# A change to a kernel

A Trainium2 kernel in raw Bass. Each change is traced through the code before it is run; then its result is given, and at the end why.

## The inputs

From the reference program:

~~~python
kernel_name = 'mk_xattn_ffn_d2_seqx_r4_8f97bb'
~~~

The reference program's inputs, by name, type and shape:

~~~text
x: float32 [32, 128, 256]
ctx_1024: float32 [32, 128, 256]
itok_BxS2_0_31: int32 [32, 128]
mask_BxS2_ff1: float32 [32, 128]
L0_xattn_Wq: float32 [256, 256]
L0_xattn_bq: float32 [256]
L0_xattn_Wk: float32 [256, 256]
L0_xattn_bk: float32 [256]
L0_xattn_Wv: float32 [256, 256]
L0_xattn_bv: float32 [256]
L0_xattn_Wo: float32 [256, 256]
L0_xattn_bo: float32 [256]
L0_ffn_router_w: float32 [8, 256]
L0_ffn_w1: float32 [8, 1024, 256]
L0_ffn_w2: float32 [8, 256, 1024]
L0_ffn_expert_scale: float32 [8]
L1_xattn_Wq_c: float32 [256, 256]
L1_xattn_bq_c: float32 [256]
L1_xattn_Wk_s: float32 [256, 256]
L1_xattn_bk_s: float32 [256]
L1_xattn_Wv_s: float32 [256, 256]
L1_xattn_bv_s: float32 [256]
L1_xattn_Wq_s: float32 [256, 256]
L1_xattn_bq_s: float32 [256]
L1_xattn_Wk_c: float32 [256, 256]
L1_xattn_bk_c: float32 [256]
L1_xattn_Wv_c: float32 [256, 256]
L1_xattn_bv_c: float32 [256]
L1_xattn_Wg: float32 [256, 512]
L1_xattn_bg: float32 [256]
L1_ffn_Wg: float32 [256, 8]
L1_ffn_bg: float32 [8]
L1_ffn_W1: float32 [8, 256, 1024]
L1_ffn_W2: float32 [8, 256, 1024]
L1_ffn_W3: float32 [8, 1024, 256]
~~~

## The kernel

This version passes the check below. Parts that the changes do not touch are left out, as marked.

~~~python
from contextlib import ExitStack
import concourse.bass as bass
import concourse.mybir as mybir
ALU = mybir.AluOpType
ACT = mybir.ActivationFunctionType
AX = mybir.AxisListType
F32, F16, I32, U32 = mybir.dt.float32, mybir.dt.float16, mybir.dt.int32, mybir.dt.uint32
P = 128
NB = 32
D = 256
DC = D // P
HEADS, HD = 16, 16
GH = 4
NG = HEADS // GH
E = 8
# ... lines 16 to 34 left out
def build(nc, a, out):
    with ExitStack() as ctx:
# ... lines 37 to 39 left out
        def region(at, size):
            end = [map_begin + at, map_begin + at + size]
# ... lines 42 to 98 left out
        cum = sb("cum", [P, E])
# ... lines 100 to 142 left out
        def first_attention():
# ... lines 144 to 154 left out
            RB = 2
# ... lines 156 to 183 left out
            RG = 4
            gtop, gidx, gidxf = sa("gtop", [P, RG, 8]), sa("gidx", [P, RG, 8], U32), sa("gidxf", [P, RG * 2])
            gd8, ge8 = sa("gd8", [P, RG, 8]), sa("ge8", [P, RG, 8])
            ghot, gjunk = sa("ghot", [P, RG * 2, E]), sa("gjunk", [P, RG * 2, E])
            ghots16 = sa("ghots16", [P, RG, E], F16)
            gcum, gat = sa("gcum", [P, RG, E]), sa("gat", [P, RG, E])
            gslot, gsidx = sa("gslot", [P, RG * 2]), sa("gsidx", [P, 4, RG * 2], U32)
            gz, gsec = sa("gz", [P, 3, RG]), sa("gsec", [P, RG])
            gw, ges = sa("gw", [P, RG, 2]), sa("ges", [P, RG * 2])
# ... lines 193 to 217 left out
            cnt_done, cnt_read, slot_steps, slot_ready = (psem(n) for n in ("cnt_done", "cnt_read", "slot_steps", "slot_ready"))
            d8_ready, e8_ready, prob_ready, sec_ready, w_steps, w_ready = (psem(n) for n in (
                "d8_ready", "e8_ready", "prob_ready", "sec_ready", "w_steps", "w_ready"))
            GROUPS = [(b, RG) for b in range(0, NB - 2 * RG, RG)] + [(b, 2) for b in range(NB - 2 * RG, NB, 2)]
            group_of = {}
            for g, (first, n) in enumerate(GROUPS):
                for j in range(n):
                    group_of[first + j] = (g, j, n)
            def inside(b):
                return 0 <= b < NB
            def last_of(b):
                if not inside(b):
                    return None
                g, j, n = group_of[b]
                return g if j == n - 1 else None
            def scattered(g, p):
                return sum(32 * GROUPS[i][1] for i in range(g + 1) if i % 4 == p)
            def nth(b):
                return 16 * (b // 2 + 1)
            def a_sync(sp):
# ... lines 238 to 286 left out
                for d, at in ((xs[0], T), (xs[1], T)):
                    sp.dma_start(d[at:at + 1, :], zrow[0:1, :]).then_inc(s_const, 16)
# ... lines 289 to 308 left out
            def a_pool(pool):
# ... lines 310 to 374 left out
                def scatter(b, k):
                    g, j, n = group_of[b]
                    if j == 0 and k == 0:
                        pool.wait_ge(slot_ready, g + 1)
                    at = 2 * j + k
                    pool.indirect_dma_start(ids[0], bass.IndirectOffsetOnAxis(ap=gsidx[:, g % 4, at:at + 1], axis=0),
                                            pairs[:, b, :], None, bounds_check=bound, oob_is_err=False).then_inc(scat[g % 4], 16)
                def scattered_at(b, k):
                    g, j, n = group_of[b]
                    if n == RG and b < NB - 3 * RG:
                        return b + RG + 4
                    if b < NB - 6:
                        return NB - 4 + (2 * (b - NB + 3 * RG) + k) // 3
                    return min(b + 6, NB + 4)
                turn = {}
                for b in range(NB):
                    for k in range(2):
                        turn.setdefault(scattered_at(b, k), []).append((b, k))
# ... lines 393 to 403 left out
                for b in range(NB + 5):
# ... lines 405 to 407 left out
                    for c in turn.get(b, ())[0:1]:
                        scatter(*c)
                    add_bias(b - 1)
                    for c in turn.get(b, ())[1:-1]:
                        scatter(*c)
                    norm1(b + 4)
                    for c in turn.get(b, ())[1:][-1:]:
                        scatter(*c)
                for p in range(4):
                    pool.wait_ge(scat[p], scattered(len(GROUPS) - 1, p))
            def a_act(act):
# ... lines 419 to 524 left out
                def expert_exp(g):
                    n = GROUPS[g][1]
# ... lines 527 to 530 left out
                def second_exp(g):
                    n = GROUPS[g][1]
                    act.wait_ge(prob_ready, g + 1)
                    if due(g):
                        act.wait_ge(w_ready, g)
                    act.activation(gsec[:, 0:n], gz[:, 2, 0:n], ACT.Exp).then_inc(sec_ready, 1)
                for b in range(-3, NB + 7):
# ... lines 538 to 553 left out
                    if last_of(b - 3) is not None:
                        expert_exp(last_of(b - 3))
                    if last_of(b - 4) is not None:
                        second_exp(last_of(b - 4))
            def a_pe(pe):
# ... lines 559 to 564 left out
                def penalty(b, r, n):
                    seg = slice(b % RB * P, (b % RB + 1) * P)
                    first, second = (code[32 * r:32 * r + n, (b // RB) % 2, i, seg] for i in range(2))
                    pe.matmul(psum[:, SB + r, :].rearrange("p (j k) -> p j k", j=HB), first, rows(second, HB), start=True, stop=False)
                def scores(b):
                    if inside(b):
                        p = b % 2
                        pe.wait_ge(q_ready, b + 1)
                        pe.wait_ge(k_ready, b + 1)
                        pe.wait_ge(code_ld[(b // RB) % 2], 16 * NR * (b // (2 * RB) + 1))
                        for r in range(NR):
                            if due(b):
                                pe.wait_ge(exp_done[r], b)
                            penalty(b, r, NC)
                        for c in range(DC):
                            for e in range(2):
                                for r in range(NR):
                                    g = slice(32 * r, 32 * r + 32)
                                    j = 2 * c + e
                                    i = pe.matmul(psum[:, SB + r, j * P:(j + 1) * P], qeo[g, p, c, e, :], kT[g, p, c, :],
                                                  start=False, stop=(j == HB - 1))
                                    if j == HB - 1:
                                        i.then_inc(s_done[r], 1)
# ... lines 588 to 638 left out
                def transpose_x(b):
                    if inside(b):
                        pe.wait_ge(xn_ready, b + 1)
                        if due(b):
                            pe.wait_ge(q_ready, b)
                        for c in range(DC):
                            i = pe.transpose(psum[:, 0, c * P:(c + 1) * P], xn[:, c * P:(c + 1) * P], ident[:, :])
                        i.then_inc(xt_done, 1)
# ... lines 647 to 656 left out
                def project_kv(b):
                    if inside(b):
# ... lines 659 to 667 left out
                        if last_of(b - 6) is not None:
                            pe.wait_ge(cnt_read, last_of(b - 6) + 1)
# ... lines 670 to 688 left out
                def transpose_x1(b):
                    if inside(b):
# ... lines 691 to 694 left out
                        else:
                            pe.wait_ge(top_done, b)
                            if last_of(b - 2) is not None:
                                pe.wait_ge(cnt_read, last_of(b - 2) + 1)
# ... lines 699 to 709 left out
                def count(g, b):
                    n = GROUPS[g][1]
# ... lines 712 to 716 left out
                    cum, tot = 264, 264 + RG * E
                    pe.matmul(psum[:, 1, cum:cum + n * E], tri16[:, :], ghots16[:, 0:n, :].rearrange("p j e -> p (j e)"), start=True, stop=(n == 1))
                    for j in range(n - 1):
                        o = psum[:, 1, cum + (j + 1) * E:cum + n * E].rearrange("p (j e) -> p j e", e=E)
                        pe.matmul(o, ones16[:, :], rows(ghots16[:, j, :], n - 1 - j), start=False, stop=(j == n - 2))
                    for j in range(n):
                        i = pe.matmul(psum[:, 1, tot:tot + E], ones16[:, :], ghots16[:, j, :], start=(j == 0), stop=(j == n - 1))
# ... lines 724 to 730 left out
                for b in range(-3, NB + 6):
                    scores(b)
# ... lines 733 to 737 left out
                    if last_of(b - 4) is not None:
                        count(last_of(b - 4), b - 3)
# ... lines 740 to 748 left out
            def a_dve(dve, tables):
# ... lines 750 to 844 left out
                def hots(g):
                    first, n = GROUPS[g]
                    dve.wait_ge(top_done, first + n)
# ... lines 848 to 858 left out
                def slots_out(g):
                    first, n = GROUPS[g]
                    cum, tot = 264, 264 + RG * E
                    dve.wait_ge(cnt_done, g + 1)
                    if due(g):
                        dve.wait_ge(slot_ready, g)
                        dve.wait_ge(w_ready, g)
                        dve.wait_ge(cnt_read, g)
                    dve.tensor_tensor(gcum[:, 0:n, :], psum[:, 1, cum:cum + n * E].rearrange("p (j e) -> p j e", e=E), rows(carry[:, :], n),
                                      ALU.add).then_inc(slot_steps, 1)
                    dve.wait_ge(slot_steps, 4 * g + 1)
                    dve.tensor_tensor(carry[:, :], psum[:, 1, tot:tot + E], carry[:, :], ALU.add).then_inc(cnt_read, 1)
                    dve.tensor_tensor(gat[:, 0:n, :], gcum[:, 0:n, :], rows(regions[:, 0, :], n), ALU.add).then_inc(slot_steps, 1)
                    dve.wait_ge(slot_steps, 4 * g + 2)
                    dve.tensor_tensor(gjunk[:, 0:2 * n, :].rearrange("p (j k) e -> p j k e", k=2), ghot[:, 0:2 * n, :].rearrange("p (j k) e -> p j k e", k=2),
                                      gat[:, 0:n, :].unsqueeze(2).to_broadcast([P, n, 2, E]), ALU.mult).then_inc(slot_steps, 1)
                    dve.wait_ge(slot_steps, 4 * g + 3)
                    dve.tensor_reduce(gslot[:, 0:2 * n], gjunk[:, 0:2 * n, :], AX.X, ALU.add).then_inc(slot_steps, 1)
                    dve.wait_ge(slot_steps, 4 * g + 4)
                    if due(g - 3):
                        dve.wait_ge(scat[g % 4], scattered(g - 4, g % 4))
                    dve.tensor_copy(slots[:, first:first + n, :].rearrange("p j k -> p (j k)"), gslot[:, 0:2 * n])
                    dve.tensor_copy(gsidx[:, g % 4, 0:2 * n], gslot[:, 0:2 * n]).then_inc(slot_ready, 1)
                def probability(g):
                    first, n = GROUPS[g]
# ... lines 884 to 894 left out
                def weights_out(g):
                    first, n = GROUPS[g]
# ... lines 897 to 908 left out
                    dve.tensor_tensor(routew[:, first:first + n, :].rearrange("p j k -> p (j k)"), ges[:, 0:2 * n],
# ... lines 910 to 934 left out
                for b in range(-3, NB + 7):
# ... lines 936 to 938 left out
                    if last_of(b - 4) is not None:
                        slots_out(last_of(b - 4))
                        if last_of(b - 4) == len(GROUPS) - 1:
                            tables(dve)
                    combine(b - 1)
                    if last_of(b - 5) is not None:
                        weights_out(last_of(b - 5))
                    if last_of(b - 3) is not None:
                        hots(last_of(b - 3))
# ... lines 948 to 950 left out
                    if last_of(b - 4) is not None:
                        probability(last_of(b - 4))
                    if b >= 0:
                        stats1(b + 4)
            def clear(pool):
                pool.wait_ge(w_ready, len(GROUPS))
# ... lines 957 to 964 left out
        def first_experts():
# ... lines 966 to 1026 left out
            def tables(dve):
# ... lines 1028 to 1033 left out
                for s in (1, 2, 4):
# ... lines 1035 to 1037 left out
                    src, dst = dst, (bend2 if dst is bend else bend)
                assert src is bend
# ... lines 1040 to 1136 left out
            def b_pe(pe, fold):
                pe.wait_ge(t_ready, 1)
                expert = {}
                def weights(e, c, part, at, n):
                    return arena[:, bass.ds(e * (CH0 * 2 * F) + (c * 2 + part) * F + at, n)]
# ... lines 1142 to 1173 left out
                def transpose_x(j):
                    if inside(j):
                        p = j % NT
                        sp.wait_ge(xlo_ready, j + 1)
                        if due(j - NT + 1):
                            sp.wait_ge(up_done, 2 * (j - NT + 1))
                        sp.dma_start_transpose(xT[:, p, :, :, :].rearrange("p h c t -> p (h c) t"),
                                               x16[:, p, :, :].rearrange("p h d -> p (h d)")).then_inc(xT_ld[p], 16)
# ... lines 1182 to 1202 left out
        def second_attention():
# ... lines 1204 to 1232 left out
            res = sa("res", [P, DC, P])
            RG, NS = 4, 5
            gtop, gidx, gidxf = sa("gtop", [P, RG, 8]), sa("gidx", [P, RG, 8], U32), sa("gidxf", [P, RG * 2])
            gd, ge, gz = sa("gd", [P, RG]), sa("ge", [P, RG]), sa("gz", [P, RG])
            ghot, gjunk = sa("ghot", [P, RG * 2, E]), sa("gjunk", [P, RG * 2, E])
            ghots16 = sa("ghots16", [P, RG, E], F16)
            gcum, gat = sa("gcum", [P, RG, E]), sa("gat", [P, RG, E])
            gslot = sa("gslot", [P, RG * 2])
            gsidx, gsidw = sa("gsidx", [P, NS, RG * 2], U32), sa("gsidw", [P, NS, RG * 2, 2], I32)
            c_const, c_cast = sem("c_const"), psem("c_cast")
            turn_done, turn_out, col_done, col_out, fold_done, fold_out = (psem(f"c_{n}") for n in ("turn", "turno", "col", "colo", "fold", "foldo"))
            yg_ld, x_ld, ctx_ld = load_sems("c_gather"), [sem(f"c_row{i}") for i in range(6)], load_sems("c_ctx")
            xs_st, scat = load_sems("c_xs_st"), [sem(f"c_scat{i}") for i in range(NS)]
            x2_steps, x2_ready, n1_stat, n1_rstd, xn_ready, xt_done, xnT_ready = (psem(f"c_{n}") for n in (
                "x2s", "x2", "n1stat", "n1rstd", "xn", "xt", "xnT"))
            ts_done, tc_done, ts_out, tc_out, vs_done, vc_done, vs_ready, vc_ready = (psem(f"c_{n}") for n in (
                "tsp", "tcp", "tso", "tco", "vsp", "vcp", "vs", "vc"))
            s_done, m_steps, m_ready, e_done, p_steps, p_ready, tp_done, pT_ready = (psem(f"c_{n}") for n in (
                "s", "ms", "m", "e", "ps", "p", "tp", "pT"))
            pv_done, both_ready, gate_done, th_ready, r_steps, r_ready, back_done, x3_ready = (psem(f"c_{n}") for n in (
                "pv", "both", "gate", "th", "rs", "r", "back", "x3"))
            n2_steps, n2_stat, n2_rstd, xn2_ready, x2t_done, x2T_ready, lg_done, top_steps, top_done = (psem(f"c_{n}") for n in (
                "n2s", "n2stat", "n2rstd", "xn2", "x2t", "x2T", "lg", "tops", "top"))
# ... lines 1256 to 1262 stand in the diff
                    group_of[first + j] = (g, j, n)
            def inside(b):
                return 0 <= b < NB
            def last_of(b):
                if not inside(b):
                    return None
                g, j, n = group_of[b]
                return g if j == n - 1 else None
            def scattered(g):
                return sum(32 * GROUPS[i][1] for i in range(g + 1) if i % NS == g % NS)
            def nth(b, n=2):
                return 16 * (b // n + 1)
            NL = 15
            def load_weights(eng, i):
                loads_ = [(w[n][:, :, :], a[f"L1_{n}"]) for n in WN]
                loads_ += [(wvc[:, :, 0:D], a["L1_Wv_c"]), (wvs[:, :, 0:D], a["L1_Wv_s"])]
                loads_ += [(wg[:, :, :], a["L1_Wg"]), (wr[:, :, :], a["L1_router"])]
                loads_ += [(t[:, :], a[f"L1_{n}"]) for t, n in ((bqc, "bqc"), (bks, "bks"), (bqs, "bqs"), (bkc, "bkc"), (bg, "bg"))]
                loads_ += [(bv[:, d, 0:D], a[f"L1_{n}"].partition_broadcast(P)) for d, n in enumerate(("bvc", "bvs"))]
                assert len(loads_) == NL
                if i == 0:
                    eng.wait_ge(a_cleared, 1)
                if i < NL:
# ... lines 1286 to 1307 left out
            def fold_pe(pe, j):
                def turn(t, bank):
# ... lines 1310 to 1313 left out
                def column(at, wt, bias):
                    for k in range(DC):
                        for o in range(DC):
                            pe.matmul(psum[:, 0, at + k:at + k + 1], wt[:, o, k * P:(k + 1) * P], bias[:, o:o + 1], start=(o == 0), stop=(o == DC - 1))
                def dot(at, x, y):
                    for o in range(DC):
                        i = pe.matmul(psum[:, 0, at:at + 1], x[:, o:o + 1].to_broadcast([P, P]), y[:, o:o + 1], start=(o == 0), stop=(o == DC - 1))
# ... lines 1321 to 1326 left out
                if j == FOLD:
                    pe.wait_ge(c_const, 16 * NL)
                    turn(w["Wq_c"], 0)
                    turn(w["Wk_s"], 5)
                elif j == FOLD + 3:
                    pe.wait_ge(turn_out, 2)
                    turn(w["Wq_s"], 0)
                    turn(w["Wk_c"], 5)
                elif j == FOLD + 6:
# ... lines 1336 to 1338 left out
                elif j == FOLD + 9:
# ... lines 1340 to 1343 left out
                elif j == FOLD + 12:
                    product(w["Wq_c"], w["Wk_s"], 5)
                elif j == FOLD + 15:
# ... lines 1347 to 1356 left out
            def fold_dve(dve, j):
# ... lines 1358 to 1361 left out
                if j == FOLD + 10:
                    dve.wait_ge(col_done, 1)
                    dve.tensor_scalar(bm[:, :, :].rearrange("p d c -> p (d c)"), psum[:, 0, 0:4], SC, None, ALU.mult)
                    for wt, at in ((wvc, 4), (wvs, 6)):
                        dve.tensor_scalar(wt[:, :, D:D + 1].rearrange("p c a -> p (c a)"), psum[:, 0, at:at + 2], SC, None, ALU.mult)
# ... lines 1367 to 1370 left out
            def c_sync(sp, first_weights):
# ... lines 1372 to 1390 left out
                for p in range(NS):
                    sp.wait_ge(scat[p], scattered(len(GROUPS) - NS + (p - len(GROUPS)) % NS))
            def c_pool(pool):
# ... lines 1394 to 1413 left out
                        pool.tensor_scalar(rstd1[:, p, 1:2], mv1[:, p, 0:1], rstd1[:, p, 0:1], -1.0, ALU.mult, ALU.mult).then_inc(n1_rstd, 1)
                def norm2(b):
                    if inside(b):
                        p = b % 2
                        pool.wait_ge(n2_stat, b + 1)
                        if due(b - 1):
                            pool.wait_ge(xn2_ready, b - 1)
                        pool.tensor_scalar(rstd2[:, p, 0:1], mv2[:, p, 1:2], EPS, None, ALU.add).then_inc(n2_rstd, 1)
                        pool.wait_ge(n2_rstd, b * 3 + 1)
                        pool.tensor_tensor(rstd2[:, p, 0:1], rstd2[:, p, 0:1], minus_half[:, :], ALU.pow).then_inc(n2_rstd, 1)
                        pool.wait_ge(n2_rstd, b * 3 + 2)
                        pool.tensor_scalar(rstd2[:, p, 1:2], mv2[:, p, 0:1], rstd2[:, p, 0:1], -1.0, ALU.mult, ALU.mult).then_inc(n2_rstd, 1)
                def scatter(b, k):
                    g, j, n = group_of[b]
                    if j == 0 and k == 0:
                        pool.wait_ge(slot_ready, g + 1)
                        pool.wait_ge(w_ready, g + 1)
                    at = 2 * j + k
                    pool.indirect_dma_start(ids[1], bass.IndirectOffsetOnAxis(ap=gsidx[:, g % NS, at:at + 1], axis=0),
                                            gsidw[:, g % NS, at, :], None, bounds_check=bound, oob_is_err=False).then_inc(scat[g % NS], 16)
                turn = {}
                at = 0
                for b in range(NB):
# ... lines 1437 to 1443 stand in the diff
                gather(0)
                gather(1)
                norm1(0)
# ... lines 1447 to 1462 stand in the diff
                for p in range(NS):
                    pool.wait_ge(scat[p], scattered(len(GROUPS) - NS + (p - len(GROUPS)) % NS))
            def c_act(act):
                act.wait_ge(a_cleared, 1)
                act.wait_ge(c_cast, 1)
                act.wait_ge(fold_out, 2)
                act.wait_ge(col_out, 1)
                def normalise_x(b):
                    if inside(b):
                        act.wait_ge(n1_rstd, 3 * b + 3)
                        if due(b):
                            act.wait_ge(xt_done, b)
                        act.activation(xn[:, :], x6[:, b % 6, :], ACT.Identity, bias=rstd1[:, b % 2, 1:2], scale=rstd1[:, b % 2, 0:1]).then_inc(xn_ready, 1)
                def xnT_out(b):
                    if inside(b):
                        act.wait_ge(xt_done, b + 1)
                        if due(b - 1):
                            act.wait_ge(s_done, b - 1)
                        act.activation(xT[:, b % 2, :, :].rearrange("p c t -> p (c t)"), psum[:, 4, D:2 * D], ACT.Copy).then_inc(xnT_ready, 1)
                def turned_out(b, d, t, done, ready):
                    if inside(b):
                        act.wait_ge(done, b + 1)
                        if due(b - 1):
# ... lines 1486 to 1490 left out
                def ctx_out(b):
                    turned_out(b, 0, tsT, ts_done, ts_out)
                def rows_out(b):
                    turned_out(b, 1, tcT, tc_done, tc_out)
# ... lines 1495 to 1509 left out
                def both_out(b):
                    if inside(b):
                        act.wait_ge(pv_done, b + 1)
                        if due(b - 1):
                            act.wait_ge(r_ready, b - 1)
                        act.activation(both[:, b % 2, :, :, :].rearrange("p d c t -> p (d c t)"), psum[:, 5, :], ACT.Copy).then_inc(both_ready, 1)
# ... lines 1516 to 1523 left out
                def normalise_x3(b):
                    if inside(b):
                        p = b % 2
                        act.wait_ge(n2_rstd, 3 * b + 3)
                        if due(b - 1):
                            act.wait_ge(xs_st[p], nth(b - 2))
                            act.wait_ge(x2t_done, b - 1)
                        act.activation(xn2[:, p, :], xnew[:, p, :], ACT.Identity, bias=rstd2[:, p, 1:2],
                                       scale=rstd2[:, p, 0:1]).then_inc(xn2_ready, 1)
                def x2T_out(b):
                    if inside(b):
                        act.wait_ge(x2t_done, b + 1)
                        if due(b):
                            act.wait_ge(lg_done, b)
                        act.activation(xn2T[:, :, :].rearrange("p c t -> p (c t)"), psum[:, 3, D:2 * D], ACT.Copy).then_inc(x2T_ready, 1)
                def second_exp(g):
                    n = GROUPS[g][1]
                    act.wait_ge(d_ready, g + 1)
                    if due(g):
                        act.wait_ge(w_ready, g)
                    act.activation(ge[:, 0:n], gd[:, 0:n], ACT.Exp).then_inc(ge_ready, 1)
                normalise_x(0)
                xnT_out(0)
                ctx_out(0)
# ... lines 1548 to 1566 stand in the diff
                def project(wt, src, at):
                    for o in range(DC):
                        for c in range(DC):
                            i = pe.matmul(psum[:, 0, at + o * P:at + (o + 1) * P], wt[:, c, o * P:(o + 1) * P], src[:, c, :],
                                          start=(c == 0), stop=(c == DC - 1))
                    return i
                def project_v(wt, src, bank):
                    for c in range(DC):
                        i = pe.matmul(psum[:, bank, 0:D + 1], src[:, c, :], wt[:, c, :], start=(c == 0), stop=(c == DC - 1))
                    return i
                def from_ctx(b):
                    if inside(b):
                        pe.wait_ge(ctx_ld[b % 2], nth(b))
                        if due(b):
                            pe.wait_ge(tc_out, b)
                        project(ms, ctxT[:, b % 2, :, :], 0).then_inc(ts_done, 1)
                        if due(b):
                            pe.wait_ge(vs_ready, b)
                        project_v(wvs, ctxT[:, b % 2, :, :], 2).then_inc(vs_done, 1)
                def transpose_x(b):
                    if inside(b):
                        pe.wait_ge(xn_ready, b + 1)
                        if due(b):
                            pe.wait_ge(xnT_ready, b)
                        if due(b - 1):
                            pe.wait_ge(pT_ready, b - 1)
                        for c in range(DC):
                            i = pe.transpose(psum[:, 4, D + c * P:D + (c + 1) * P], xn[:, c * P:(c + 1) * P], ident[:, :])
                        i.then_inc(xt_done, 1)
                def from_rows(b):
                    if inside(b):
                        pe.wait_ge(xnT_ready, b + 1)
                        pe.wait_ge(ts_out, b + 1)
                        project(mc, xT[:, b % 2, :, :], D).then_inc(tc_done, 1)
                        if due(b):
                            pe.wait_ge(vc_ready, b)
                        project_v(wvc, xT[:, b % 2, :, :], 1).then_inc(vc_done, 1)
                def scores(b):
                    if inside(b):
                        pe.wait_ge(ts_out, b + 1)
                        if due(b):
                            pe.wait_ge(e_done, b)
                        if due(b - 2):
                            pe.wait_ge(x2T_ready, b - 2)
                        for c in range(DC):
                            pe.matmul(psum[:, 3, P:2 * P], tsT[:, b % 2, c, :], xT[:, b % 2, c, :], start=(c == 0), stop=(c == DC - 1))
                        pe.wait_ge(tc_out, b + 1)
                        for c in range(DC):
                            i = pe.matmul(psum[:, 3, 0:P], tcT[:, b % 2, c, :], ctxT[:, b % 2, c, :], start=(c == 0), stop=(c == DC - 1))
                        i.then_inc(s_done, 1)
# ... lines 1617 to 1623 left out
                def values(b):
                    if inside(b):
# ... lines 1626 to 1630 left out
                        for d in range(2):
                            for c in range(DC):
                                at = (d * DC + c) * P
                                i = pe.matmul(psum[:, 5, at:at + P], va[:, b % 2, 1 - d, c * P:(c + 1) * P], prT[:, d, :], start=True, stop=True)
# ... lines 1635 to 1660 left out
                def logits(b):
                    if inside(b):
                        pe.wait_ge(x2T_ready, b + 1)
                        if due(b):
                            pe.wait_ge(top_done, b)
                        if last_of(b - 1) is not None:
                            pe.wait_ge(cnt_read, last_of(b - 1) + 1)
                        for c in range(DC):
                            i = pe.matmul(psum[:, 7, 0:E], xn2T[:, c, :], wr[:, c, :], start=(c == 0), stop=(c == DC - 1))
                        i.then_inc(lg_done, 1)
                def count(g):
                    n = GROUPS[g][1]
                    pe.wait_ge(hot_ready, g + 1)
                    if due(g):
                        pe.wait_ge(cnt_read, g)
                    cum, tot = E, E + RG * E
                    pe.matmul(psum[:, 7, cum:cum + n * E], tri16[:, :], ghots16[:, 0:n, :].rearrange("p j e -> p (j e)"), start=True, stop=(n == 1))
                    for j in range(n - 1):
                        o = psum[:, 7, cum + (j + 1) * E:cum + n * E].rearrange("p (j e) -> p j e", e=E)
                        pe.matmul(o, ones16[:, :], rows(ghots16[:, j, :], n - 1 - j), start=False, stop=(j == n - 2))
                    for j in range(n):
                        i = pe.matmul(psum[:, 7, tot:tot + E], ones16[:, :], ghots16[:, j, :], start=(j == 0), stop=(j == n - 1))
                    i.then_inc(cnt_done, 1)
                pe.wait_ge(fold_out, 2)
                pe.wait_ge(col_out, 1)
                from_ctx(0)
                transpose_x(0)
# ... lines 1688 to 1705 stand in the diff
                def add_experts(b):
                    if inside(b):
                        x, rw = x6[:, b % 6, :], routew[:, b, :]
                        dve.wait_ge(yg_ld[b % 2], 2 * nth(b))
                        dve.wait_ge(x_ld[b % 6], nth(b, 6))
                        if due(b - 1):
                            dve.wait_ge(n1_rstd, 3 * (b - 1))
                        dve.scalar_tensor_tensor(out=ytmp[:, :], in0=yg[:, b % 2, 0, :], scalar=rw[:, 0:1], in1=x,
                                                 op0=ALU.mult, op1=ALU.add).then_inc(x2_steps, 1)
                        dve.wait_ge(x2_steps, 2 * b + 1)
                        dve.scalar_tensor_tensor(out=x, in0=yg[:, b % 2, 1, :], scalar=rw[:, 1:2], in1=ytmp[:, :],
                                                 op0=ALU.mult, op1=ALU.add).then_inc(x2_ready, 1)
                        dve.wait_ge(x2_ready, b + 1)
                        dve.bn_stats(st1[:, :], x).then_inc(x2_steps, 1)
                        dve.wait_ge(x2_steps, 2 * b + 2)
                        dve.bn_aggr(mv1[:, b % 2, :], st1[:, :]).then_inc(n1_stat, 1)
                def softmax(b):
                    if inside(b):
                        dve.wait_ge(s_done, b + 1)
                        q = va[:, b % 2, :, D:D + 1].rearrange("p d a -> p (d a)")
                        dve.tensor_reduce(mtop[:, :], psum[:, 3, 0:2 * P].rearrange("p (d k) -> p d k", d=2), AX.X, ALU.max).then_inc(m_steps, 1)
                        dve.wait_ge(m_steps, 2 * b + 1)
                        dve.tensor_tensor(mtop[:, :], mtop[:, :], q, ALU.add).then_inc(m_steps, 1)
# ... lines 1729 to 1768 left out
                def vs_out(b):
                    if inside(b):
                        dve.wait_ge(vs_done, b + 1)
                        if due(b - 1):
                            dve.wait_ge(pv_done, b - 1)
                        dve.tensor_tensor(va[:, b % 2, 1, :], psum[:, 2, 0:D + 1], bv[:, 1, :], ALU.add).then_inc(vs_ready, 1)
                def vc_out(b):
                    if inside(b):
                        dve.wait_ge(vc_done, b + 1)
                        dve.tensor_tensor(va[:, b % 2, 0, :], psum[:, 1, 0:D + 1], bv[:, 0, :], ALU.add).then_inc(vc_ready, 1)
# ... lines 1779 to 1790 left out
                def hots(g):
                    first, n = GROUPS[g]
                    dve.wait_ge(top_done, first + n)
                    if due(g):
                        dve.wait_ge(ge_ready, g)
                        dve.wait_ge(cnt_done, g)
                        dve.wait_ge(slot_ready, g)
                    dve.tensor_copy(gidxf[:, 0:2 * n].rearrange("p (j k) -> p j k", k=2), gidx[:, 0:n, 0:2]).then_inc(hot_steps, 1)
                    dve.tensor_tensor(gd[:, 0:n], gtop[:, 0:n, 1:2].rearrange("p j a -> p (j a)"), gtop[:, 0:n, 0:1].rearrange("p j a -> p (j a)"),
                                      ALU.subtract).then_inc(d_ready, 1)
                    dve.wait_ge(hot_steps, 2 * g + 1)
                    dve.tensor_tensor(ghot[:, 0:2 * n, :], rows(iota8[:, :], 2 * n), cols(gidxf[:, 0:2 * n], E), ALU.is_equal).then_inc(hot_steps, 1)
                    dve.wait_ge(hot_steps, 2 * g + 2)
                    pick = ghot[:, 0:2 * n, :].rearrange("p (j k) e -> p j k e", k=2)
                    dve.tensor_tensor(ghots16[:, 0:n, :], pick[:, :, 0, :], pick[:, :, 1, :], ALU.add).then_inc(hot_ready, 1)
                def weights_out(g):
                    first, n = GROUPS[g]
                    to = gsidw[:, g % NS, 0:2 * n, :].rearrange("p (j k) a -> p j k a", k=2)
                    of = lambda k: to[:, :, k, 1:2].bitcast(F32).rearrange("p j a -> p (j a)")
                    dve.wait_ge(ge_ready, g + 1)
                    if due(g - NS + 1):
                        dve.wait_ge(scat[g % NS], scattered(g - NS))
                    dve.tensor_scalar(gz[:, 0:n], ge[:, 0:n], 1.0, H_SCALE * W_SCALE, ALU.add, ALU.mult).then_inc(w_steps, 1)
                    dve.tensor_copy(to[:, :, :, 0:1].rearrange("p j k a -> p j (k a)"), cols(tokens[:, first:first + n], 2))
                    dve.wait_ge(w_steps, 2 * g + 1)
# ... lines 1816 to 1831 stand in the diff
                                             op0=ALU.is_le, op1=ALU.mult).then_inc(slot_steps, 1)
                    dve.wait_ge(slot_steps, m + 3)
                    dve.tensor_tensor(gjunk[:, 0:2 * n, :].rearrange("p (j k) e -> p j k e", k=2), ghot[:, 0:2 * n, :].rearrange("p (j k) e -> p j k e", k=2),
                                      gat[:, 0:n, :].unsqueeze(2).to_broadcast([P, n, 2, E]), ALU.mult).then_inc(slot_steps, 1)
                    dve.wait_ge(slot_steps, m + 4)
                    dve.tensor_reduce(gslot[:, 0:2 * n], gjunk[:, 0:2 * n, :], AX.X, ALU.add).then_inc(slot_steps, 1)
                    dve.wait_ge(slot_steps, m + 5)
                    dve.tensor_scalar(gslot[:, 0:2 * n], gslot[:, 0:2 * n], float(SPARE1), None, ALU.add).then_inc(slot_steps, 1)
                    dve.wait_ge(slot_steps, m + 6)
                    if due(g - NS + 1):
                        dve.wait_ge(scat[g % NS], scattered(g - NS))
                    dve.tensor_copy(gsidx[:, g % NS, 0:2 * n], gslot[:, 0:2 * n]).then_inc(slot_ready, 1)
                add_experts(0)
                vs_out(0)
                add_experts(1)
                vc_out(0)
                for b in range(NB + 3):
                    softmax(b)
# ... lines 1850 to 1864 stand in the diff
        NQ = len(PIECES)
        UW = 2 * DC * P + D
        RING = 4
        assert NQ + CBLK == 8 and PIECES[-1][1] == P
        def second_experts():
            work = region(SHARED + 44 * 1024, WEIGHTS - 44 * 1024)
            def sa(name, shape, dt=F32):
                return work("d_" + name, shape, dt)
            slot_ids = sa("slot_ids", [P, E * CBLK, 2], I32)
            gi = sa("gi", [P, E * CBLK], I32)
            xg = sa("xg", [P, 2, CBLK, D])
            xT = sa("xT", [P, 2, 2, DC, CAP], F16)
            wst = sa("wst", [P, 2, UW])
            w16 = sa("w16", [P, RING, 2, UW], F16)
            sg = sa("sg", [P, 2, CAP])
            hf = sa("hf", [P, 2, CAP])
            h16 = sa("h16", [P, 2, 2, CAP], F16)
            rowsum = sa("rowsum", [P, CBLK, D])
            d_ids, d_idx, w_ld = load_sems("d_ids"), psem("d_idx"), load_sems("d_weights")
            g_ld = [[sem(f"d_gather{p}_{k}") for k in range(CBLK)] for p in range(2)]
            row_ld, d_clear = sem("d_row_load"), psem("d_clear")
            whi, wlo, tx_done, xhi, xlo = (psem(f"d_{n}") for n in ("whi", "wlo", "tx", "xhi", "xlo"))
            up_done, silu_done, h_ready, hhi, hlo, down_done, y_ready = (psem(f"d_{n}") for n in (
                "up", "silu", "h", "hhi", "hlo", "down", "y"))
# ... lines 1889 to 1902 left out
            def d_sync(sp):
                for i, (first, last) in enumerate(((0, CBLK), (CBLK, E * CBLK))):
                    sp.dma_start(slot_ids[:, first:last, :], ids[1][first * P:last * P, :].rearrange("(j p) a -> p j a", p=P),
# ... lines 1906 to 1913 left out
            def d_pool(pool):
# ... lines 1915 to 1917 left out
                for i, (first, last) in enumerate(((0, CBLK), (CBLK, E * CBLK))):
                    pool.wait_ge(d_ids[i], 16)
                    pool.tensor_copy(gi[:, first:last], slot_ids[:, first:last, 0:1].rearrange("p k a -> p (k a)")).then_inc(d_idx, 1)
# ... lines 1921 to 1952 left out
            def d_pe(pe):
                def transpose_x(e, p, k):
                    pe.wait_ge(g_ld[p][k], 16 * (e // 2 + 1))
                    if due(CBLK * e + k):
                        pe.wait_ge(xlo, CBLK * e + k)
                    for c in range(DC):
                        i = pe.transpose(psum[:, NQ - 1, 2 * P + c * P:2 * P + (c + 1) * P], xg[:, p, k, c * P:(c + 1) * P], ident[:, :])
                    i.then_inc(tx_done, 1)
                def up(e, p, fc, q):
                    u = e * FC + fc
                    at, n = PIECES[q]
# ... lines 1964 to 1969 left out
                    for m in range(2):
                        terms = [(c, px, pw) for c in range(DC) for px, pw in ((0, 0), (1, 0), (0, 1))]
                        for k, (c, px, pw) in enumerate(terms):
                            col = (m * DC + c) * P
                            i = pe.matmul(psum[:, q, m * n:(m + 1) * n], w16[:, fc % RING, pw, col:col + P], xT[:, p, px, c, at:at + n],
# ... lines 1975 to 2004 left out
            def d_act(act):
# ... lines 2006 to 2015 left out
                def silu(u, fc, q):
                    at, n = PIECES[q]
# ... lines 2018 to 2020 left out
                    act.activation(sg[:, fc % 2, at:at + n], psum[:, q, 0:n], ACT.Silu, scale=1.0 / (X_SCALE * W_SCALE)).then_inc(silu_done, 1)
# ... lines 2022 to 2042 left out
            def d_dve(dve):
# ... lines 2044 to 2054 left out
                def hidden(u, fc, q):
                    at, n = PIECES[q]
# ... lines 2057 to 2059 left out
                    dve.scalar_tensor_tensor(out=hf[:, fc % 2, at:at + n], in0=psum[:, q, n:2 * n], scalar=H_SCALE / (X_SCALE * W_SCALE),
                                             in1=sg[:, fc % 2, at:at + n], op0=ALU.mult, op1=ALU.mult).then_inc(h_ready, 1)
# ... lines 2062 to 2172 left out
~~~

## The check

Each version is built for the chip and then run in the instruction-level simulator with its race detector on. The run must end, and the outputs must be finite and agree with the reference within bounds. A version can fail by a data race, a semaphore race, a deadlock, NaN or inf, wrong values, a read of memory that it has not written, or a refusal by the build. The simulator fills memory that was never written with NaN and refuses most reads of bytes that still belong to an earlier tile.

## Change 1, to the kernel above

~~~diff
--- before.py
+++ after.py
@@ -1256,7 +1256,7 @@
             d_ready, ge_ready, hot_steps, hot_ready, cnt_done, cnt_read, slot_steps, slot_ready, w_steps, w_ready = (psem(f"c_{n}") for n in (
                 "d", "ge", "hots", "hot", "cnt", "cntr", "slots", "slot", "ws", "w"))
             SC = D ** -0.5
-            GROUPS = [(b, RG) for b in range(0, NB - 2 * RG, RG)] + [(NB - 8, 2), (NB - 6, 2), (NB - 4, 2), (NB - 2, 1), (NB - 1, 1)]
+            GROUPS = [(b, RG) for b in range(0, NB - RG, RG)] + [(NB - 4, 2), (NB - 2, 1), (NB - 1, 1)]
             group_of = {}
             for g, (first, n) in enumerate(GROUPS):
                 for j in range(n):
@@ -1437,7 +1437,7 @@
                     g, j, n = group_of[b]
                     for k in range(2):
                         at = max(at, b - j + n + 3)
-                        if len(turn.get(at, ())) == 3:
+                        if len(turn.get(at, ())) == (2 if at < NB - 3 else 4):
                             at += 1
                         turn.setdefault(at, []).append((b, k))
                 assert max(turn) == NB + 3
@@ -1447,16 +1447,11 @@
                 gather(2)
                 norm1(1)
                 for b in range(NB + 4):
-                    s = turn.get(b, ())
                     norm2(b - 2)
-                    for c in s[0:1]:
+                    for c in turn.get(b, ()):
                         scatter(*c)
                     norm1(b + 2)
-                    for c in s[1:2]:
-                        scatter(*c)
                     gather(b + 3)
-                    for c in s[2:3]:
-                        scatter(*c)
                 for p in range(2):
                     pool.wait_ge(x3_st[p], nth(NB - 2 + p))
                     pool.wait_ge(xs_st[p], nth(NB - 2 + p))
@@ -1548,19 +1543,19 @@
                 normalise_x(1)
                 rows_out(0)
                 xnT_out(1)
-                for b in range(NB + 2):
+                for b in range(NB + 3):
+                    if last_of(b - 3) is not None:
+                        second_exp(last_of(b - 3))
                     expo(b)
+                    ctx_out(b + 1)
                     normalise_x3(b - 2)
-                    ctx_out(b + 1)
                     gate(b - 1)
                     x2T_out(b - 2)
+                    rows_out(b + 1)
                     pT_out(b)
                     normalise_x(b + 2)
-                    rows_out(b + 1)
-                    if last_of(b - 2) is not None:
-                        second_exp(last_of(b - 2))
+                    both_out(b)
                     xnT_out(b + 2)
-                    both_out(b)
             def c_pe(pe):
                 pe.wait_ge(a_cleared, 1)
                 pe.wait_ge(c_const, 16 * NL)
@@ -1688,18 +1683,18 @@
                 from_rows(0)
                 transpose_x(1)
                 for b in range(NB + 3):
+                    scores(b)
                     if last_of(b - 3) is not None:
                         count(last_of(b - 3))
-                    scores(b)
                     from_ctx(b + 1)
                     gate(b - 1)
                     transpose_x3(b - 2)
+                    from_rows(b + 1)
                     transpose_p(b)
                     logits(b - 2)
-                    from_rows(b + 1)
-                    transpose_x(b + 2)
                     values(b)
                     back(b - 1)
+                    transpose_x(b + 2)
             def c_dve(dve):
                 dve.wait_ge(a_cleared, 1)
                 dve.wait_ge(c_const, 16 * NL)
@@ -1816,16 +1811,19 @@
                     dve.reciprocal(of(0), gz[:, 0:n]).then_inc(w_steps, 1)
                     dve.wait_ge(w_steps, 2 * g + 2)
                     dve.tensor_tensor(of(1), of(0), ge[:, 0:n], ALU.mult).then_inc(w_ready, 1)
-                def slots_out(g):
+                def places(g):
                     first, n = GROUPS[g]
-                    cum, tot, m = E, E + RG * E, 6 * g
+                    cum, tot = E, E + RG * E
                     dve.wait_ge(cnt_done, g + 1)
                     if due(g):
                         dve.wait_ge(cnt_read, g)
                     dve.tensor_tensor(gcum[:, 0:n, :], psum[:, 7, cum:cum + n * E].rearrange("p (j e) -> p j e", e=E), rows(carry[:, :], n),
                                       ALU.add).then_inc(slot_steps, 1)
-                    dve.wait_ge(slot_steps, m + 1)
+                    dve.wait_ge(slot_steps, 6 * g + 1)
                     dve.tensor_tensor(carry[:, :], psum[:, 7, tot:tot + E], carry[:, :], ALU.add).then_inc(cnt_read, 1)
+                def slots_out(g):
+                    first, n = GROUPS[g]
+                    m = 6 * g
                     dve.tensor_tensor(gat[:, 0:n, :], gcum[:, 0:n, :], rows(regions[:, 1, :], n), ALU.add).then_inc(slot_steps, 1)
                     dve.wait_ge(slot_steps, m + 2)
                     dve.scalar_tensor_tensor(out=gat[:, 0:n, :], in0=gcum[:, 0:n, :], scalar=float(CAP), in1=gat[:, 0:n, :],
@@ -1850,15 +1848,18 @@
                     g = last_of(b - 3)
                     if g is not None:
                         weights_out(g)
-                        slots_out(g)
                     normalise(b)
+                    if g is not None:
+                        places(g)
                     add_experts(b + 2)
                     mix(b - 1)
+                    vs_out(b + 1)
+                    vc_out(b + 1)
                     top(b - 2)
                     if last_of(b - 2) is not None:
                         hots(last_of(b - 2))
-                    vs_out(b + 1)
-                    vc_out(b + 1)
+                    if g is not None:
+                        slots_out(g)
                     residual(b - 1)
             return c_sync, c_pool, c_act, c_pe, c_dve, load_weights, scaled, first_rows, fold_pe, fold_act, fold_dve
         PIECES = [(at, min(2 * P, CAP - at)) for at in range(0, CAP, 2 * P)]
~~~

### Trace

1. The hunks, in order.
 - `GROUPS`: seven groups of four (first blocks 0, 4, ..., 24), then (28,2), (30,1), (31,1). That is 10 groups instead of 11.
 - `turn`: cap of 2 scatters per trip while `at < 29`, else 4.
 - Pool loop: all of a trip's scatters are placed between `norm2(b - 2)` and `norm1(b + 2)`.
 - ACT loop: `range(NB + 3)`; `second_exp(last_of(b - 3))` first; `rows_out`, `ctx_out` and `both_out` moved (banks 0 and 5).
 - PE loop: `scores` before `count`; `from_rows` earlier; `transpose_x(b + 2)` last (banks 0, 1, 3, 4, 7).
 - DVE: `slots_out` split into `places` (bank 7, `gcum`, `carry`, `cnt_read`) and `slots_out` (`gat`, `gjunk`, `gslot`, `gsidx`, `slot_ready`).
 - DVE loop: `weights_out`, `normalise`, `places`, `add_experts`, `mix`, `vs_out`, `vc_out`, `top`, `hots`, `slots_out`, `residual`.

2. Groups and final counts. The blocks covered are 7*4 + 2 + 1 + 1 = 32. The last blocks of groups 5 to 9 are 23, 27, 29, 30 and 31. With `NS` = 5, the closing wait uses 5 + (p - 10) % 5 = 5 + p, so each of groups 5 to 9 is the last on its semaphore. The end waits match the new list.

3. Does the builder's assertion hold?
 - `at = max(at, b - j + n + 3)` starts group 0 at 7, giving 7,7,8,8,9,9,10,10. Group 1 starts at 11.
 - Group 5 starts at 27, giving 27,27,28,28, then four at 29.
 - Group 6 starts at 31, with four at 31 and four at 32. Group 7 has four at 33, group 8 two at 34, group 9 two at 35.
 - The maximum is 35, which `assert max(turn) == NB + 3` wants. The pool loop `range(NB + 4)` reaches trip 35.

4. Does a scatter at trip b stop Pool before something DVE needs? A group's first scatter is in trip first + n + 3. DVE's `slots_out` for it is in trip last + 3 = first + n + 2, one earlier. What DVE needs from Pool in that earlier trip is `norm2`, `norm1`, `gather` and the scatters of group g - 5, which Pool issues in program order before the scatter. No cycle arises from Pool's side alone.

5. ACT's `second_exp(g)`, moved to trip last + 3. It waits `act.wait_ge(d_ready, g + 1)`, incremented in `hots(g)` in DVE trip last + 2. It also waits `w_ready` at g, from `weights_out(g - 1)`. `weights_out(g)` in DVE trip last + 3 waits `ge_ready` at g + 1, and ACT issues that at the head of the same trip. For group 9 this is trip 34, which the widened `range(NB + 3)` includes.

6. PE and ACT reordering.
 - `from_rows(b + 1)` waits `xnT_ready` at b + 2; `xnT_out(b + 1)` was issued in ACT's trip b - 1.
 - It also waits `vc_ready` at b + 1, from `vc_out(b)` in DVE trip b - 1.
 - `rows_out(b + 1)` now stands before `pT_out(b)` on ACT, and PE likewise issues `from_rows(b + 1)` before `transpose_p(b)`.
 - `both_out(b)` before `xnT_out(b + 2)` agrees with `values(b)` before `transpose_x(b + 2)` on PE.
 The bodies of `transpose_p`, `pT_out`, `gate` and `back` are left out; the printed waits show no inversion.

7. `places` split from `slots_out`. `slot_steps` per group: one in `places`, then increments up to m + 6, waited as 6 * g + 1 and m + 2 to m + 6. The first `gat` instruction reads `gcum`, whose writer was awaited by `dve.wait_ge(slot_steps, 6 * g + 1)` in `places(g)` in the same trip, ahead of it on the same queue. `logits(b - 2)` waits `cnt_read` for `last_of(b - 3)`; `places` comes before `top(b - 2)` in trip b, so that wait can be met.

8. `hots` against `slots_out`, which have changed order. In trip b the DVE loop issues `hots(last_of(b - 2))` and only then `slots_out(g)` with g = `last_of(b - 3)`. `hots(g)` begins with `dve.wait_ge(slot_ready, g)` under `if due(g)`, protecting `ghot`, which `slots_out(g - 1)` reads. Can the two belong to consecutive groups in one trip? That happens when the last blocks of two groups differ by one.

9. By hand.
 - First trips: trip 5 issues `hots(0)` with no wait; trip 6 issues `slots_out(0)`, so `slot_ready` = 1. `hots(1)` is in trip 9 (last block 7) and wants 1: met.
 - Middle: group 3 ends at 15, so `slots_out(3)` is in trip 18; `hots(4)` is in trip 21 and wants 4: met.
 - Group 6 ends at 27, so `slots_out(6)` in trip 30 makes 7. `hots(7)` in trip 31 (block 29) wants 7: met.
 - Trip 32: `last_of(30)` is 8 and `last_of(29)` is 7. `hots(8)` waits `slot_ready` >= 8, while the count is 7. The eighth increment is the last line of `slots_out(7)`, which stands after `hots(8)` in the same trip on the same engine.

10. Is there another source of that increment, or might `due(8)` be false? The printed `slot_ready` increment is the one in `slots_out`, once per group. The definition of `due` is left out, but its uses (`due(g - 3)` with `scattered(g - 4)`, `due(g - NS + 1)` with `scattered(g - NS)`) fit only a test for a positive argument. So the wait is emitted for g = 8. The Trainium skill describes each engine as having its own instruction stream synchronised through semaphores, so the wait at DVE's head also holds back the increment that would satisfy it.

11. Did the old order meet this? There `slots_out(g)` ran right after `weights_out(g)`, ahead of `top` and `hots` in the trip, so each increment preceded its wait. The short tail groups (30,1) and (31,1) expose the move; trip 33 would repeat it with `hots(9)` and `slots_out(8)`.

12. Consequences and ranking. DVE stops in trip 32, so `hot_ready` never reaches 9 and PE stops at `count(8)` in trip 33. Pool's scatters for group 7 at trip 33 wait `slot_ready` >= 8 for ever. This is independent of timing. No printed line shows an earlier race or wrong value, and the assertion holds. The forecast is a deadlock on DVE's own semaphore in trip 32 of the second attention.

Verdict before the run: it deadlocks (chance of passing: 3 in 100).

### Result

The version deadlocked.

~~~text
DeadlockException: Deadlock detected!
simulate(): machine quiescent with 14 timeline(s) still parked — deadlock:
  Core 0: DVE waits for an instruction of its own.
  Core 0: DVE is stuck at I-37690 (TensorCopy, kernel.py:1793): c_slot (Sem168) is 7 and must be >= 8. DVE I-37707 (TensorCopy, kernel.py:1841) would add 1, but comes 10 instructions after this wait, on the same engine; 2 more instructions would add to it.
  Core 0: PL is stuck at I-3789 (EventSemaphore, just before kernel.py:1421): c_n2stat (Sem153) is 31 and must be >= 32. DVE I-37716 (BNStatsAggregate, kernel.py:1763
~~~

## Trying a fix

Step 9 found it: the stuck TensorCopy at line 1793 is in hots(8), and c_slot at 7 lacks the increment of line 1841 in slots_out(7), ten instructions later. Placing slots_out(g) between top and hots restores the order. Pool's cut-off line only follows from DVE's stop.

~~~diff
--- before.py
+++ after.py
@@ -1857,8 +1857,8 @@
                     vc_out(b + 1)
                     top(b - 2)
+                    if g is not None:
+                        slots_out(g)
                     if last_of(b - 2) is not None:
                         hots(last_of(b - 2))
-                    if g is not None:
-                        slots_out(g)
                     residual(b - 1)
             return c_sync, c_pool, c_act, c_pe, c_dve, load_weights, scaled, first_rows, fold_pe, fold_act, fold_dve
~~~

In trips 32 and 33, slots_out(7) and slots_out(8) now precede hots(8) and hots(9), and read ghot before it is rewritten. slots_out needs only places(g) and scatters of group g - 5, so it adds no cycle. The split and the new groups stay. The risk is a race or deadlock behind the first fault, in the reordered PE and ACT work whose bodies are partly left out. Chance of passing: 85 in 100.

The patched version passed the check.

The pass confirms that the cycle is gone and that it hid no second fault in the simulator; the patched version was not run on a chip. The patch cures the fault: the order changes only in trips 32 and 33, where `slots_out` gives up its place behind `hots`. The fix's "slots_out needs only places(g) and scatters of group g - 5" is incomplete as to data: it also reads `ghot`, which `hots(g)` writes. `hots(g)` is issued one trip earlier, so this adds no cycle.

## Why change 1 failed

The rule is in the code: where a wait and every increment that could meet it are on one in-order queue, enough of those increments must be issued first. Before the change, `slots_out(g)` stood ahead of `hots` in each trip, so the one-block tail groups did no harm.

A chip should hang too, though the version was not run on one: the Trainium skill states under PSUM that the VectorE queue is strict FIFO, and under Debugging Trainium Hangs it lists an unsatisfiable set of semaphore waits among the usual causes of a hang.

The trace in hindsight. The forecast was right, for the right cause. Step 9 decided it.

Step 12 is false in one place: "Pool's scatters for group 7 at trip 33 wait `slot_ready` >= 8 for ever". Pool does not reach them. `norm2(b - 2)` comes first in the trip, and `norm2(31)` waits `n2_stat` >= 32; the message shows Pool stuck there at 31, since `residual(31)` stands behind DVE's stop.

Step 8 says that `hots(g)` begins with the `slot_ready` wait; it begins with the one on `top_done`, and those on `ge_ready` and `cnt_done` also come first, which does not change the conclusion. Step 9 says that trip 5 issues `hots(0)` "with no wait", which is false for the same reason: the wait on `top_done` is unconditional, and those on `ge_ready`, `cnt_done` and `slot_ready` are absent. Step 10 inferred `due` from its uses, its definition being left out; the stuck wait settles that it is emitted for group 8. Step 6 rested partly on the left-out `transpose_p`, `gate` and `back`; the patched version keeps that PE and ACT order, so no fault there shows in the simulator.

To carry over. When a pipelined loop's calls are reordered on one engine, check each wait whose increments all come from the same engine, above all in the trips where the shortest groups make both calls meet. Enough increments to meet the wait must be issued before it.
